# A change to a kernel

A Trainium2 kernel in raw Bass. Each change is traced through the code before it is run; then its result is given, and at the end why.

## The inputs

From the reference program:

~~~python
kernel_name = 'mk_gnn_resnorm_d2_gnn_r8_9c3471'
~~~

The reference program's inputs, by name, type and shape:

~~~text
x: float32 [6250, 256]
src: int32 [100000]
dst: int32 [100000]
edge_attr_64: float32 [100000, 64]
L0_gnn_eps: float32 []
L0_gnn_ee_w1: float32 [64, 256]
L0_gnn_ee_b1: float32 [256]
L0_gnn_ee_w2: float32 [256, 256]
L0_gnn_ee_b2: float32 [256]
L0_gnn_w1: float32 [256, 1024]
L0_gnn_b1: float32 [1024]
L0_gnn_g1: float32 [1024]
L0_gnn_be1: float32 [1024]
L0_gnn_w2: float32 [1024, 1024]
L0_gnn_b2: float32 [1024]
L0_gnn_g2: float32 [1024]
L0_gnn_be2: float32 [1024]
L0_gnn_w3: float32 [1024, 256]
L0_gnn_b3: float32 [256]
L0_gnn_bn_g: float32 [256]
L0_gnn_bn_b: float32 [256]
L1_gnn_W: float32 [256, 256]
L1_gnn_att: float32 [4, 128]
~~~

## The kernel

This version passes the check below. Parts that the changes do not touch are left out, as marked.

~~~python
from contextlib import ExitStack
import concourse.bass as bass
from concourse import mybir
ALU = mybir.AluOpType
ACT = mybir.ActivationFunctionType
AX = mybir.AxisListType
# ... lines 7 to 23 stand in the diff
TABLE = HEADS * GROW + HEADS * PARTS // 2
BIG = 2.0 ** 100
BANKS = 3
# ... lines 27 to 32 left out
COUNT_ROW = {UNIT: 1, GROUP: 3}
class Chain:
    def __init__(self, eng, sem):
        self.eng, self.sem, self.base, self.count = eng, sem, None, 0
    def note(self, ins):
        self.count += 1
        ins.then_inc(self.sem, 1)
        return self.count
    def reach(self, count):
        self.eng.wait_ge(self.sem, count if self.base is None else self.base + count)
    def step(self, ins):
        self.reach(self.note(ins))
    def enter(self):
        self.reg = self.eng.alloc_register(f"{self.sem.name}_count")
        self.eng.reg_mov(self.reg, self.count)
        self.before = self.count
    def begin(self):
        self.base, self.count = self.eng.snap(self.reg, min_val=0, max_val=MANY * 64), 0
    def end(self):
        self.eng.reg_add(self.reg, self.reg, self.count)
    def leave(self, trips):
        self.count, self.base = self.before + trips * self.count, None
class Walk:
    def __init__(self, eng, plan, name, size=UNIT):
        self.eng, self.plan, self.size = eng, plan, size
        self.row = COUNT_ROW[size]
        self.tile = eng.alloc_register(f"{name}_tile")
        self.node = eng.alloc_register(f"{name}_node")
# ... lines 61 to 64 left out
    def place(self):
        return (self.eng.snap(self.tile, min_val=0, max_val=ALL_TILES - self.size),
                self.eng.snap(self.node, min_val=0, max_val=NODE_TILES))
    def advance(self):
        eng = self.eng
        eng.reg_add(self.tile, self.tile, self.size)
        eng.reg_add(self.left, self.left, -1)
        with eng.If_eq(self.left, 0):
            eng.reg_add(self.node, self.node, 1)
            node = eng.snap(self.node, min_val=0, max_val=NODE_TILES)
            eng.reg_load(self.tile, self.plan[0:1, 0, bass.ds(node, 1)])
            eng.reg_load(self.left, self.plan[0:1, self.row, bass.ds(node, 1)])
class Rounds:
    def __init__(self, eng, plan, name, size=UNIT):
        self.eng, self.name, self.size = eng, name, size
# ... lines 80 to 88 left out
    def seen(self, sems, at, k=None):
        sem = sems[at % AHEAD] if k is None else sems[self.size * (at % AHEAD) + k]
        self.eng.wait_ge(sem, self.now[1 + at // AHEAD])
    def landed(self, sems, at, k=None):
        sem = sems[at % AHEAD] if k is None else sems[self.size * (at % AHEAD) + k]
        self.eng.wait_ge(sem, self.now[at // AHEAD] * 16)
def bass_gnn_resnorm(nc, x, srcT, dstT, dst_rows, eaT, eps, ee_w1, ee_b1, ee_w2, ee_b2, w1, b1, g1T,
                     be1T, w2, b2, g2T, be2T, w3, b3, bn_g, bn_b, gat_wT, att_src, att_dst, out):
    with ExitStack() as ctx:
        def sb(name, shape, dt=F32):
            return ctx.enter_context(nc.sbuf_tensor(name, shape, dt))
        in_phase = []
        def phase_sem(name):
            in_phase.append(nc.alloc_semaphore(name))
            return in_phase[-1]
# ... lines 104 to 107 left out
        table = nc.dram_tensor("wh_table", (NODE_TILES * P, TABLE), F32, kind="Internal").ap()
        x1_dram = nc.dram_tensor("x1_rows", (NODE_TILES * P, D), F32, kind="Internal").ap()
# ... lines 110 to 120 stand in the diff
        w3s = sb("w3s", [P, H // P, D])
        gat_w = sb("gat_w", [P, D // P, D])
        g1s, be1s = sb("g1s", [P, H // P]), sb("be1s", [P, H // P])
        g2s, be2s = sb("g2s", [P, H // P]), sb("be2s", [P, H // P])
# ... lines 125 to 130 left out
        eps2 = sb("eps2", [P, 1])
        powers = sb("powers", [P, 4])
        score_dst = sb("score_dst", [P, NODE_TILES + 1, HEADS])
        z_max = sb("z_max", [P, NODE_TILES + 1, HEADS])
        SUM0 = D + EMB + 1
        sums = sb("sums", [P, (NODE_TILES + 1) * SUM0])
        sum0 = sums[:, :].rearrange("p (b f) -> p b f", f=SUM0)
# ... lines 138 to 144 stand in the diff
                n *= s
            v = tensor[:, at[0]:at[0] + n]
            at[0] += n
            if len(shape) == 2:
                return v.rearrange("p (a b) -> p a b", b=shape[1])
# ... lines 150 to 155 stand in the diff
            dst_neg = take(arena, at, [TILE_ROWS, P])
            hi, lo = take(arena, at, [TILE_ROWS]), take(arena, at, [TILE_ROWS])
            tile_no, tile_back = take(arena, at, [TILE_ROWS]), take(arena, at, [TILE_ROWS])
# ... lines 159 to 161 left out
            firsts, counts = take(arena, at, [NODE_TILES]), take(arena, at, [NODE_TILES])
            total, wanted = take(arena, at, [1]), take(arena, at, [NODE_TILES])
# ... lines 164 to 175 stand in the diff
            def _(sp):
# ... lines 177 to 198 stand in the diff
                g.iota(tile_no, [[P, TILE_ROWS]], base=0, channel_multiplier=1,
                       allow_small_or_imprecise_dtypes=True).then_inc(made, 1)
                g.iota(base_lo, [[P, NODE_TILES]], base=0, channel_multiplier=0,
                       allow_small_or_imprecise_dtypes=True).then_inc(made, 1)
# ... lines 203 to 210 stand in the diff
                g.memset(ident[:, :], 0.0).then_inc(pool_steps, 1)
# ... lines 212 to 217 stand in the diff
            def _(dve):
                v, chain = nc.vector, Chain(dve, own_steps)
                dve.wait_ge(plan_in, 32)
                v.tensor_copy(dst_cols[:, :], cols_i)
# ... lines 222 to 246 left out
                for size, times, shift in ((UNIT, 1.0, 1), (GROUP, DIV_GROUP, 16)):
                    row = COUNT_ROW[size]
# ... lines 249 to 251 left out
                    chain.step(v.tensor_scalar(plan[0:1, row, 0:NODE_TILES], counts_i[0:1, 0:NODE_TILES], shift,
                                               None, ALU.logical_shift_right))
                    v.memset(plan[0:1, row, NODE_TILES:], MANY)
                    chain.step(v.tensor_reduce(total[0:1, :], plan[0:1, row, 0:NODE_TILES], AX.X, ALU.add))
# ... lines 256 to 284 stand in the diff
            idx_set = many("idx_set")
            block = own.enter_context(nc.Block())
            @block.sync
            def _(sp):
# ... lines 289 to 346 stand in the diff
            def _(pe):
                for s in hid_mm + sum_mm:
# ... lines 349 to 359 stand in the diff
                with pe.Fori(0, rounds.trips):
                    rounds.begin()
                    for u in range(AHEAD):
                        hidden(u + 1)
                        rounds.seen(hits_set, u)
                        rounds.seen(hid_set, u)
                        rounds.seen(sum_out, u - 2)
                        for k in range(UNIT):
                            rounds.landed(xg_in, u, k)
                            nc.tensor.matmul(ps_sum[u % 2][:, 0, 0:D], hits[:, u, k, :], xg[:, UNIT * u + k, :],
                                             start=(k == 0), stop=(k == UNIT - 1))
                            mm = nc.tensor.matmul(ps_sum[u % 2][:, 1, 0:EMB + 2], hits[:, u, k, :],
                                                  hid[:, u % 2, k, :], start=(k == 0), stop=(k == UNIT - 1))
                        mm.then_inc(sum_mm[u], 1)
                    rounds.end()
# ... lines 375 to 399 stand in the diff
                        v.tensor_tensor(to[:, 0:D + EMB].rearrange("p (a f) -> p a f", a=2),
                                        to[:, 0:D + EMB].rearrange("p (a f) -> p a f", a=2),
# ... lines 402 to 408 stand in the diff
        end_phase()
        attention(nc, locals())
        end_phase()
        output_norm(nc, locals())
def total_zero(v, chain, total):
# ... lines 414 to 426 stand in the diff
        def sem(name):
# ... lines 428 to 434 stand in the diff
        h0, hT = take(arena, at, [D]), take(arena, at, [KD, P])
        a1, a2 = take(arena, at, [H]), take(arena, at, [H])
        a1T, a2T = take(arena, at, [KH, P]), take(arena, at, [KH, P])
        y, x1, x1T = take(arena, at, [D]), take(arena, at, [D]), take(arena, at, [KD, P])
# ... lines 439 to 458 left out
        def pipeline(eng, body, chain=None, last=NODE_TILES):
# ... lines 460 to 480 left out
        block = own.enter_context(nc.Block())
        @block.sync
        def _(sp):
            def body(i):
                if runs(i, 0):
                    if past(i):
                        sp.wait_ge(h0_used, i)
                    sp.dma_start(xa, rows(e["x"], i)).then_inc(xa_in, 16)
                if runs(i, 4):
                    t = i - 4
                    sp.wait_ge(x1_set, t + 1)
                    sp.dma_start(rows(e["x1_dram"], t), x1).then_inc(x1_stored, 16)
                if runs(i, 3):
                    t = i - 3
                    if past(i, 3):
                        sp.wait_ge(xc_used, t)
                    sp.dma_start(xc, rows(e["x"], t)).then_inc(xc_in, 16)
                if runs(i, 4):
                    t = i - 4
                    sp.wait_ge(parts_set, t + 1)
                    sp.dma_start(rows(e["table"], t), wh_row).then_inc(wh_stored, 16)
            pipeline(sp, body)
            sp.wait_ge(x1_stored, 16 * NODE_TILES)
            sp.wait_ge(wh_stored, 16 * NODE_TILES)
        @block.gpsimd
        def _(pool):
            g, chain = nc.gpsimd, Chain(pool, pool_steps)
            def edges(i):
                if past(i):
                    pool.wait_ge(edge_t, i)
                    pool.wait_ge(h0_used, i)
                g.tensor_tensor(edge_sum, sum0[:, bass.ds(i, 1), D:].rearrange("p a f -> p (a f)"),
# ... lines 513 to 519 stand in the diff
                chain.step(g.tensor_tensor(wh_parts[:, 0:HEADS], wh_scores, no_change, ALU.add))
                chain.step(g.tensor_tensor(rest, wh_scores, wh_parts[:, 0:HEADS], ALU.subtract))
                chain.step(g.tensor_tensor(wh_parts[:, HEADS:2 * HEADS], rest, no_change, ALU.add))
                g.tensor_tensor(wh_parts[:, 2 * HEADS:], rest, wh_parts[:, HEADS:2 * HEADS],
                                ALU.subtract).then_inc(parts_set, 1)
            def body(i):
                if runs(i, 3):
                    factors(i - 3, a2_var, mv2, a2_set)
                if runs(i, 4):
                    factors(i - 4, y_var, mvx, y_set)
                if runs(i, 1):
                    factors(i - 1, a1_var, mv1, a1_set)
                if runs(i, 4):
                    factors(i - 4, x1_var, mvx, x1_fac)
                if runs(i, -1):
                    edges(i + 1)
                if runs(i, 4):
                    parts(i - 4)
# ... lines 538 to 540 left out
        def _(pe):
            t_ = nc.tensor
            ident = e["ident"]
            def turn(to, of, n):
                for k in range(n):
                    mm = t_.transpose(to[:, k * P:(k + 1) * P], of[:, k * P:(k + 1) * P], ident[:, :])
# ... lines 547 to 657 left out
        def _(dve):
# ... lines 659 to 677 left out
            def body(i):
# ... lines 679 to 698 left out
                if runs(i, 0):
# ... lines 700 to 703 left out
                    chain.step(v.scalar_tensor_tensor(h0, xa, e["eps2"][:, 0:1],
                                                      sum0[:, bass.ds(i, 1), 0:D].rearrange("p a f -> p (a f)"),
                                                      ALU.mult, ALU.add))
                    v.scalar_tensor_tensor(h0, e["ee_b2_all"][:, :], edge_sum[:, EMB:EMB + 1], h0,
                                           ALU.mult, ALU.add).then_inc(h0_used, 1)
                if runs(i, 4):
# ... lines 710 to 714 left out
                    v.tensor_scalar(x1, y, mvx[:, 2:3], mvx[:, 3:4], ALU.mult, ALU.add).then_inc(x1_set, 1)
                if runs(i, 0):
                    dve.wait_ge(h0_used, i + 1)
                    dve.wait_ge(e_mm, i + 1)
                    v.tensor_tensor(h0, ps_e[:, 1, :], h0, ALU.add).then_inc(h_set, 1)
                if runs(i, 4):
# ... lines 721 to 729 left out
                    v.tensor_reduce(wh_scores.rearrange("p (h o) -> p h o", o=1),
                                    prod.rearrange("p (h c) -> p h c", h=HEADS), AX.X, ALU.add).then_inc(wh_set, 1)
            pipeline(dve, body, chain)
def attention(nc, env):
    e, phase_sem = env, env["phase_sem"]
    take, sums, sum1, plan = e["take"], e["sums"], e["sum1"], e["plan"]
    src_cols, dst_cols, ident = e["src_cols"], e["dst_cols"], e["ident"]
    with ExitStack() as own:
        def many(name, n=AHEAD):
            return [phase_sem(f"{name}{i}") for i in range(n)]
        def ps(name, shape, dt=F32):
            return own.enter_context(nc.psum_tensor(name, shape, dt))
        at = [e["SPARE"]]
        rows = take(sums, at, [AHEAD * GROUP * TABLE])
        rows_by_slot = rows.rearrange("p (t c) -> p t c", c=TABLE)
        whg = rows_by_slot[:, :, 0:HEADS * GROW].rearrange("p t (h c) -> p t h c", h=HEADS)
        parts = rows.bitcast(BF16).rearrange("p (t c) -> p t c", c=2 * TABLE)[:, :, 2 * HEADS * GROW:]
# ... lines 747 to 766 stand in the diff
        ps_miss = ps("ps_miss", [P, GROUP, P], BF16)
# ... lines 768 to 776 left out
        ones_set = phase_sem("g_ones")
        HALF = GROUP // 2
        PART_ROWS = GROUP * PARTS * HEADS
        steps = phase_sem("g_steps")
        block = own.enter_context(nc.Block())
# ... lines 782 to 784 left out
        def _(pool):
# ... lines 786 to 788 left out
            rounds, walk = Rounds(pool, plan, "whg", GROUP), Walk(pool, plan, "whg", GROUP)
            def prepare(p):
                u = p % AHEAD
                rounds.seen(miss_set, p - AHEAD)
                rounds.seen(half_mm, p - AHEAD)
# ... lines 794 to 800 stand in the diff
                for k in range(GROUP):
                    if k == HALF:
                        rounds.seen(att_mm, p - AHEAD)
                        g.tensor_tensor(idle, idle, idle, ALU.subtract)
                    g.indirect_dma_start(rows_by_slot[:, GROUP * u + k, :], None,
                                         e["table"], bass.IndirectOffsetOnAxis(ap=idx[u][:, k:k + 1], axis=0)
                                         ).then_inc(whg_in[GROUP * u + k], 16)
            for p in range(AHEAD):
                prepare(p)
            with pool.Fori(0, rounds.trips):
# ... lines 811 to 814 left out
            for n in range(AHEAD * GROUP):
                pool.wait_ge(whg_in[n], pool.snap(rounds.trips * 16) + 16)
        @block.scalar
        def _(act):
# ... lines 819 to 822 left out
            def hit(p):
# ... lines 824 to 826 left out
                a.activation(hits[:, slot(p), :], miss[:, slot(p, 2), :], ACT.Copy, bias=1.0,
                             scale=-1.0).then_inc(hits_set[s], 1)
                rounds.seen(turned, p)
                rounds.seen(node_mm, p - 2)
                a.activation(hitsT[:, slot(p, 2), :], ps_miss[:, :, :], ACT.Copy, bias=1.0,
                             scale=-1.0).then_inc(hitsT_set[s], 1)
            def flatten(p):
# ... lines 834 to 836 left out
                a.activation(flat[:, p % 2, 0:PART_ROWS].rearrange("p (k c) -> p k c", k=GROUP),
                             parts[:, slot(p), :], ACT.Copy).then_inc(flat_set[p % AHEAD], 1)
            def turned_parts(p):
                rounds.seen(parts_turned, p)
                rounds.seen(top_mm, p - 2, GROUP - 1)
                a.activation(partsT[0:PART_ROWS, p % 2, :], ps_parts[0:PART_ROWS, :], ACT.Copy).then_inc(
                    partsT_set[p % AHEAD], 1)
            def shrinks(p):
                rounds.seen(fall_set, p)
                rounds.seen(att_out, p - 2)
                a.activation(shrink[:, p % 2, :], fall[:, p % 2, :], ACT.Exp).then_inc(shrink_set[p % AHEAD], 1)
# ... lines 848 to 958 left out
        def _(dve):
# ... lines 960 to 986 left out
            def tops(p):
# ... lines 988 to 1008 left out
                v.tensor_tensor(fall[:, q, :], z, node_z[:, q, 0:HEADS], ALU.subtract).then_inc(fall_set[s], 1)
# ... lines 1010 to 1012 left out
            def exponents(p):
# ... lines 1014 to 1019 left out
                v.tensor_scalar(zp[:, slot(p, 2), :], ze, 0.0, None, ALU.min).then_inc(zp_set[p % AHEAD], 1)
            def accumulate(p, node):
# ... lines 1022 to 1024 left out
                to = sum1[:, bass.ds(node, 1), :].rearrange("p a (h c) -> p (a h) c", h=HEADS)
                for h in range(HEADS):
                    ins = v.scalar_tensor_tensor(to[:, h, :], to[:, h, :], shrink[:, p % 2, h:h + 1],
                                                 ps_sum[p % 2][:, h, :], ALU.mult, ALU.add)
                ins.then_inc(att_out[p % AHEAD], 1)
            def part(p):
                if p >= 1:
                    exponents(p - 1)
                node = tops(p)
# ... lines 1034 to 1048 left out
def output_norm(nc, env):
    e, phase_sem, take, sum1 = env, env["phase_sem"], env["take"], env["sum1"]
# ... lines 1051 to 1097 stand in the diff
                    body(2 * j + q, q, j)
# ... lines 1099 to 1143 stand in the diff
    import concourse.bacc as bacc
    from concourse.bass_utils import run_bass_kernel_spmd
# ... lines 1146 to 1170 left out
    for name, v in arrays.items():
        v = np.ascontiguousarray(v)
        fed[f"in_{name}"] = v
        args.append(nc.dram_tensor(f"in_{name}", v.shape, mybir.dt.from_np(v.dtype), kind="ExternalInput").ap())
# ... lines 1175 to 1178 left out
~~~

## The check

Each version is built for the chip and then run in the instruction-level simulator with its race detector on. The run must end, and the outputs must be finite and agree with the reference within bounds. A version can fail by a data race, a semaphore race, a deadlock, NaN or inf, wrong values, a read of memory that it has not written, or a refusal by the build. The simulator fills memory that was never written with NaN and refuses most reads of bytes that still belong to an earlier tile.

## Change 1, to the kernel above

~~~diff
--- before.py
+++ after.py
@@ -7,17 +7,20 @@
 F32 = mybir.dt.float32
 I32 = mybir.dt.int32
 BF16 = mybir.dt.bfloat16
+F32R = mybir.dt.float32r
 P = 128
 N_NODES, N_EDGES = 6250, 100000
 D, EDIM, EMB, H = 256, 64, 256, 1024
 HEADS, C = 4, 64
 NODE_TILES = -(-N_NODES // P)
 EDGE_TILES = -(-N_EDGES // P)
+BATCH = 7
 UNIT = 2
 AHEAD = 4
 GROUP = 6
 PAD_TILES = 2 * AHEAD * GROUP
 ALL_TILES = EDGE_TILES + PAD_TILES
+B_HIGH, B_LOW = 64, 96
 TILE_ROWS = -(-EDGE_TILES // P)
 GROW = C + 1
 PARTS = 3
@@ -110,11 +113,12 @@
         plan = sb("plan", [1, 5, NODE_TILES + 1], I32)
         src_cols = sb("src_cols", [P, ALL_TILES], I32)
         dst_cols = sb("dst_cols", [P, ALL_TILES])
-        node_base = sb("node_base", [P, NODE_TILES + 1, GROUP])
+        node_base = sb("node_base", [P, NODE_TILES + 1])
         iota_row = sb("iota_row", [P, P])
         ident = sb("ident", [P, P])
         ident_bf = sb("ident_bf", [P, P], BF16)
-        ee_w1b = sb("ee_w1b", [EDIM + 1, EMB])
+        ee_whl = sb("ee_whl", [P, EMB], F32R)
+        ee_whb = sb("ee_whb", [P, EMB], F32R)
         ee_w2s = sb("ee_w2s", [P, 2, D])
         w1s = sb("w1s", [P, D // P, H])
         w2s = sb("w2s", [P, H // P, H])
@@ -138,7 +142,11 @@
         SUM1 = HEADS * GROW
         sum1 = sums[:, 0:(NODE_TILES + 1) * SUM1].rearrange("p (b f) -> p b f", f=SUM1)
         SPARE = (NODE_TILES + 1) * SUM1
-        arena = sb("arena", [P, 7000])
+        ARENA = 7000
+        def phase_arena(own, columns=ARENA):
+            arenas.append(f"arena{len(arenas)}")
+            return own.enter_context(nc.sbuf_tensor(arenas[-1], [P, columns], F32))
+        arenas = []
         def take(tensor, at, shape):
             n = 1
             for s in shape:
@@ -150,6 +158,10 @@
             if len(shape) == 3:
                 return v.rearrange("p (a b c) -> p a b c", b=shape[1], c=shape[2])
             return v
+        first = ExitStack()
+        arena = phase_arena(first)
+        at_raw = [ARENA - 2 * EMB]
+        ee_w1_raw, ee_b1_raw = take(arena, at_raw, [EMB]), take(arena, at_raw, [EMB])
         with ExitStack() as own:
             at = [0]
             dst_f = take(arena, at, [TILE_ROWS, P])
@@ -164,12 +176,21 @@
             counts_i = own.enter_context(nc.sbuf_tensor("counts_i", [1, NODE_TILES + 1], I32))
             rows_i = sums[:, ALL_TILES:ALL_TILES + TILE_ROWS * P].bitcast(I32).rearrange("p (c e) -> p c e", e=P)
             cols_i = sums[:, 0:ALL_TILES].bitcast(I32)
-            plan_in, loaded = phase_sem("plan_in"), phase_sem("loaded")
+            plan_in, loaded, weights_in = phase_sem("plan_in"), phase_sem("loaded"), phase_sem("weights_in")
             made = phase_sem("made")
             ranged = phase_sem("ranged")
             reduced = phase_sem("reduced")
             own_steps, pool_steps = phase_sem("plan_steps"), phase_sem("const_steps")
+            iota_made = phase_sem("iota_made")
+            POOL_ZEROS = ALL_TILES + TILE_ROWS * P
+            ACT_ZEROS = sums.shape[1] - (sums.shape[1] - POOL_ZEROS) // 2 // P * P
             block = own.enter_context(nc.Block())
+            @block.scalar
+            def _(act):
+                act.wait_ge(iota_made, 1)
+                to = sums[:, ACT_ZEROS:].rearrange("p (n e) -> p n e", e=P)
+                nc.scalar.activation(to, iota_row[:, :].rearrange("p (o e) -> p o e", o=1).to_broadcast(
+                    [P, to.shape[1], P]), ACT.Copy, scale=0.0)
             def every_partition(row, n):
                 return row.rearrange("(o n) -> o n", o=1).to_broadcast([P, n])
             @block.sync
@@ -177,22 +198,20 @@
                 sp.dma_start(rows_i[:, :, :], dst_rows).then_inc(plan_in, 16)
                 sp.dma_start(cols_i, dstT).then_inc(plan_in, 16)
                 sp.dma_start(src_cols[:, :], srcT).then_inc(loaded, 16)
-                sp.dma_start(ee_w1b[0:EDIM, :], ee_w1).then_inc(loaded, 16)
-                sp.dma_start(ee_w1b[EDIM:EDIM + 1, :], ee_b1.rearrange("(o n) -> o n", o=1)).then_inc(loaded, 16)
-                n = 3
+                for q in range(2):
+                    sp.dma_start(ee_w1_raw[q * EDIM:(q + 1) * EDIM, :], ee_w1).then_inc(loaded, 16)
+                for row in (B_HIGH, B_LOW):
+                    sp.dma_start(ee_b1_raw[row:row + 1, :], ee_b1.rearrange("(o n) -> o n", o=1)).then_inc(loaded, 16)
+                sp.dma_start(self_row[:, 0:EMB], every_partition(ee_b1, EMB)).then_inc(loaded, 16)
+                sp.dma_start(eps2[:, :], every_partition(eps, 1)).then_inc(loaded, 16)
+                sp.wait_ge(loaded, 16 * 7)
                 for to, of in [(ee_w2s, ee_w2), (w1s, w1), (w2s, w2), (w3s, w3), (gat_w, gat_wT)]:
-                    sp.dma_start(to[:, :, :], of.rearrange("(k p) n -> p k n", p=P)).then_inc(loaded, 16)
-                    n += 1
+                    sp.dma_start(to[:, :, :], of.rearrange("(k p) n -> p k n", p=P)).then_inc(weights_in, 16)
                 for to, of in [(g1s, g1T), (be1s, be1T), (g2s, g2T), (be2s, be2T)]:
-                    sp.dma_start(to[:, :], of).then_inc(loaded, 16)
-                    n += 1
+                    sp.dma_start(to[:, :], of).then_inc(weights_in, 16)
                 for to, of in [(b1_all, b1), (b2_all, b2), (ee_b2_all, ee_b2), (b3_all, b3),
                                (bn_g_all, bn_g), (bn_b_all, bn_b), (att_s, att_src), (att_d, att_dst)]:
-                    sp.dma_start(to[:, :], every_partition(of, to.shape[1])).then_inc(loaded, 16)
-                    n += 1
-                sp.dma_start(self_row[:, 0:EMB], every_partition(ee_b1, EMB)).then_inc(loaded, 16)
-                sp.dma_start(eps2[:, :], every_partition(eps, 1)).then_inc(loaded, 16)
-                sp.wait_ge(loaded, 16 * (n + 2))
+                    sp.dma_start(to[:, :], every_partition(of, to.shape[1])).then_inc(weights_in, 16)
             @block.gpsimd
             def _(pool):
                 g = nc.gpsimd
@@ -203,8 +222,8 @@
                 g.iota(base_hi, [[P, NODE_TILES]], base=P - 1, channel_multiplier=0,
                        allow_small_or_imprecise_dtypes=True).then_inc(made, 1)
                 g.iota(iota_row[:, :], [[1, P]], base=0, channel_multiplier=0,
-                       allow_small_or_imprecise_dtypes=True)
-                g.iota(node_base[:, :, :], [[P, NODE_TILES + 1], [0, GROUP]], base=0, channel_multiplier=0,
+                       allow_small_or_imprecise_dtypes=True).then_inc(iota_made, 1)
+                g.iota(node_base[:, :], [[P, NODE_TILES + 1]], base=0, channel_multiplier=0,
                        allow_small_or_imprecise_dtypes=True)
                 for n, c in enumerate((LN_EPS, -0.5, -1.0, 0.0)):
                     g.memset(powers[:, n:n + 1], c)
@@ -212,6 +231,7 @@
                 pool.wait_ge(pool_steps, 1)
                 g.affine_select(out=ident[:, :], in_=ident[:, :], compare_op=ALU.not_equal, fill=1.0, base=0,
                                 pattern=[[-1, P]], channel_multiplier=1)
+                g.memset(sums[:, POOL_ZEROS:ACT_ZEROS], 0.0)
                 pool.wait_ge(ranged, 1)
                 g.partition_all_reduce(ranges_all, ranges, P, bass.bass_isa.ReduceOp.max).then_inc(reduced, 1)
             @block.vector
@@ -256,29 +276,42 @@
                     chain.step(v.tensor_scalar(counts_i[0:1, 0:1], total[0:1, :], float(AHEAD - 1), None, ALU.add))
                     chain.step(v.tensor_scalar(plan[0:1, row + 1, 0:1], counts_i[0:1, 0:1], 2, None,
                                                ALU.logical_shift_right))
-                v.memset(sum0, 0.0)
+                v.memset(sums[:, 0:POOL_ZEROS], 0.0)
         with ExitStack() as own:
+            split_steps = phase_sem("split_steps")
             block = own.enter_context(nc.Block())
             @block.vector
             def _(dve):
-                v = nc.vector
+                v, chain = nc.vector, Chain(dve, split_steps)
+                v.memset(ee_whb[EDIM:, :].bitcast(F32), 0.0)
+                v.tensor_copy(ee_whb[0:EDIM, :], ee_w1_raw[0:EDIM, :])
+                chain.step(v.tensor_copy(ee_whl[:, :], ee_w1_raw))
+                v.tensor_tensor(ee_whl[EDIM:, :], ee_w1_raw[EDIM:, :], ee_whl[EDIM:, :].bitcast(F32), ALU.subtract)
+                high, low = slice(B_HIGH, B_HIGH + 1), slice(B_LOW, B_LOW + 1)
+                v.tensor_copy(ee_whb[high, :], ee_b1_raw[high, :])
+                chain.step(v.tensor_copy(ee_whb[low, :], ee_b1_raw[low, :]))
+                v.tensor_tensor(ee_whb[low, :], ee_b1_raw[low, :], ee_whb[low, :].bitcast(F32), ALU.subtract)
                 v.tensor_scalar(self_row[:, 0:EMB], self_row[:, 0:EMB], 0.0, None, ALU.max)
                 v.memset(self_row[:, EMB:], 1.0)
                 v.tensor_scalar(eps2[:, :], eps2[:, :], 2.0, None, ALU.add)
                 v.tensor_copy(ident_bf[:, :], ident[:, :])
+        first.close()
         with ExitStack() as own:
-            at = [0]
+            arena, at = phase_arena(own, ARENA - 2 * 2 * UNIT * P), [0]
             xg = take(arena, at, [AHEAD * UNIT, D])
             hid = take(arena, at, [2, UNIT, (EMB + 2)])
             ea = take(arena, at, [AHEAD, UNIT * P])
+            ea_high, ea_low = [own.enter_context(nc.sbuf_tensor(name, [P, 2, UNIT * P], F32R))
+                               for name in ("ea_high", "ea_low")]
             hits = take(arena, at, [AHEAD, UNIT, P])
-            rel = take(arena, at, [AHEAD, UNIT])
+            rel = take(arena, at, [2, UNIT])
             idx = [own.enter_context(nc.sbuf_tensor(f"idx{u}", [P, UNIT], I32)) for u in range(AHEAD)]
             ps_hid = [own.enter_context(nc.psum_tensor(f"ps_hid{i}", [P, UNIT, EMB], F32)) for i in range(2)]
             ps_sum = [own.enter_context(nc.psum_tensor(f"ps_sum{i}", [P, 2, 512], F32)) for i in range(2)]
             def many(name, n=AHEAD):
                 return [phase_sem(f"{name}{i}") for i in range(n)]
-            ea_in, xg_in = many("ea_in"), many("xg_in", AHEAD * UNIT)
+            ea_in, xg_in = [many("ea_in"), many("ea_in_again")], many("xg_in", AHEAD * UNIT)
+            high_set, low_set = many("high_set"), many("low_set")
             rel_set, hits_set = many("rel_set"), many("hits_set")
             hid_mm, hid_set, sum_mm, sum_out = many("hid_mm"), many("hid_set"), many("sum_mm"), many("sum_out")
             ones_set = phase_sem("ones_set")
@@ -289,58 +322,73 @@
                 rounds, walk = Rounds(sp, plan, "ea"), Walk(sp, plan, "ea")
                 def load(p):
                     tile, _ = walk.place()
-                    rounds.seen(hid_mm, p - AHEAD)
-                    sp.dma_start(ea[0:EDIM, p % AHEAD, :], eaT[:, bass.ds(tile * P, UNIT * P)]).then_inc(
-                        ea_in[p % AHEAD], 16)
+                    rounds.seen(low_set, p - AHEAD)
+                    for q in range(2):
+                        sp.dma_start(ea[q * EDIM:(q + 1) * EDIM, p % AHEAD, :],
+                                     eaT[:, bass.ds(tile * P, UNIT * P)]).then_inc(ea_in[q][p % AHEAD], 16)
                     walk.advance()
                 load(0)
+                load(1)
                 with sp.Fori(0, rounds.trips):
                     rounds.begin()
                     for u in range(AHEAD):
-                        load(u + 1)
+                        load(u + 2)
                     rounds.end()
+                sp.wait_ge(weights_in, 16 * 17)
             @block.gpsimd
             def _(pool):
                 g = nc.gpsimd
-                for s in rel_set + idx_set:
+                for s in idx_set:
                     pool.sem_inc(s, 1)
                 rounds, walk = Rounds(pool, plan, "xg"), Walk(pool, plan, "xg")
-                def prepare(p):
-                    u = p % AHEAD
+                def index(p):
+                    tile, _ = walk.place()
                     rounds.seen(sum_mm, p - AHEAD)
-                    tile, node = walk.place()
-                    g.tensor_copy(idx[u][:, :], src_cols[:, bass.ds(tile, UNIT)]).then_inc(idx_set[u], 1)
-                    g.tensor_tensor(rel[:, u, :], dst_cols[:, bass.ds(tile, UNIT)],
-                                    node_base[:, bass.ds(node, 1), 0:UNIT].rearrange("p a b -> p (a b)"),
-                                    ALU.subtract).then_inc(rel_set[u], 1)
+                    g.tensor_copy(idx[p % AHEAD][:, :], src_cols[:, bass.ds(tile, UNIT)]).then_inc(
+                        idx_set[p % AHEAD], 1)
+                def gather(p):
                     rounds.seen(idx_set, p)
                     walk.advance()
                     for k in range(UNIT):
-                        g.indirect_dma_start(xg[:, UNIT * u + k, :], None, x,
-                                             bass.IndirectOffsetOnAxis(ap=idx[u][:, k:k + 1], axis=0)
-                                             ).then_inc(xg_in[UNIT * u + k], 16)
-                prepare(0)
+                        g.indirect_dma_start(xg[:, UNIT * (p % AHEAD) + k, :], None, x,
+                                             bass.IndirectOffsetOnAxis(ap=idx[p % AHEAD][:, k:k + 1], axis=0)
+                                             ).then_inc(xg_in[UNIT * (p % AHEAD) + k], 16)
+                index(0)
+                walk.advance()
+                index(1)
+                gather(0)
                 with pool.Fori(0, rounds.trips):
                     rounds.begin()
                     for u in range(AHEAD):
-                        prepare(u + 1)
+                        index(u + 2)
+                        gather(u + 1)
                     rounds.end()
                 for k in range(UNIT):
                     pool.wait_ge(xg_in[k], pool.snap(rounds.trips * 16) + 16)
             @block.scalar
             def _(act):
-                for s in hid_set:
+                for s in hid_set + high_set:
                     act.sem_inc(s, 1)
                 rounds = Rounds(act, plan, "hid")
+                def high(p):
+                    for q in range(2):
+                        rounds.landed(ea_in[q], p)
+                    rounds.seen(hid_mm, p - 2)
+                    rounds.seen(low_set, p - 2)
+                    nc.scalar.activation(ea_high[:, p % 2, :], ea[:, p % AHEAD, :], ACT.Copy).then_inc(
+                        high_set[p % AHEAD], 1)
                 def relu(p):
                     rounds.seen(hid_mm, p)
                     rounds.seen(sum_mm, p - 2)
                     nc.scalar.activation(hid[:, p % 2, :, 0:EMB], ps_hid[p % 2][:, :, :],
                                          ACT.Relu).then_inc(hid_set[p % AHEAD], 1)
+                high(0)
+                high(1)
                 relu(0)
                 with act.Fori(0, rounds.trips):
                     rounds.begin()
                     for u in range(AHEAD):
+                        high(u + 2)
                         relu(u + 1)
                     rounds.end()
             @block.tensor
@@ -349,11 +397,15 @@
                     pe.sem_inc(s, 1)
                 rounds = Rounds(pe, plan, "mm")
                 def hidden(p):
-                    rounds.landed(ea_in, p)
+                    rounds.seen(high_set, p)
+                    rounds.seen(low_set, p)
                     rounds.seen(hid_set, p - 2)
                     for k in range(UNIT):
-                        mm = nc.tensor.matmul(ps_hid[p % 2][:, k, :], ea[0:EDIM + 1, p % AHEAD, k * P:(k + 1) * P],
-                                              ee_w1b[:, :], start=True, stop=True)
+                        tile = slice(k * P, (k + 1) * P)
+                        nc.tensor.matmul(ps_hid[p % 2][:, k, :], ea_high[:, p % 2, tile], ee_whl[:, :],
+                                         start=True, stop=False)
+                        mm = nc.tensor.matmul(ps_hid[p % 2][:, k, :], ea_low[:, p % 2, tile], ee_whb[:, :],
+                                              start=False, stop=True)
                     mm.then_inc(hid_mm[p % AHEAD], 1)
                 pe.wait_ge(ones_set, 1)
                 hidden(0)
@@ -375,25 +427,44 @@
             @block.vector
             def _(dve):
                 v = nc.vector
-                for s in hits_set + sum_out:
+                for s in hits_set + sum_out + low_set + rel_set:
                     dve.sem_inc(s, 1)
                 v.memset(hid[:, :, :, EMB:EMB + 1], 1.0)
                 v.memset(hid[:, :, :, EMB + 1:EMB + 2], 0.0)
-                v.memset(ea[EDIM:EDIM + 1, :, :], 1.0).then_inc(ones_set, 1)
+                v.memset(ea_low[EDIM:, :, :].bitcast(F32), 1.0).then_inc(ones_set, 1)
                 rounds, walk = Rounds(dve, plan, "sum"), Walk(dve, plan, "sum")
+                before = dve.alloc_register("node_before")
+                def low(p):
+                    rounds.seen(high_set, p)
+                    rounds.seen(hid_mm, p - 2)
+                    v.tensor_tensor(ea_low[0:EDIM, p % 2, :], ea[0:EDIM, p % AHEAD, :],
+                                    ea_high[0:EDIM, p % 2, :].bitcast(F32), ALU.subtract).then_inc(
+                                        low_set[p % AHEAD], 1)
                 def compare(p):
+                    rounds.seen(hits_set, p - 2)
+                    tile, node = walk.place()
+                    v.tensor_tensor(rel[:, p % 2, :], dst_cols[:, bass.ds(tile, UNIT)],
+                                    node_base[:, bass.ds(node, 1)].to_broadcast([P, UNIT]),
+                                    ALU.subtract).then_inc(rel_set[p % AHEAD], 1)
+                    node_before = dve.snap(before, min_val=0, max_val=NODE_TILES)
+                    dve.reg_mov(before, walk.node)
                     rounds.seen(rel_set, p)
                     rounds.seen(sum_mm, p - AHEAD)
                     for k in range(UNIT):
-                        ins = v.tensor_scalar(hits[:, p % AHEAD, k, :], iota_row[:, :], rel[:, p % AHEAD, k:k + 1],
+                        ins = v.tensor_scalar(hits[:, p % AHEAD, k, :], iota_row[:, :], rel[:, p % 2, k:k + 1],
                                               None, ALU.is_equal)
                     ins.then_inc(hits_set[p % AHEAD], 1)
+                    walk.advance()
+                    return node_before
+                dve.reg_mov(before, 0)
+                low(0)
+                low(1)
                 compare(0)
                 with dve.Fori(0, rounds.trips):
                     rounds.begin()
                     for u in range(AHEAD):
-                        compare(u + 1)
-                        _, node = walk.place()
+                        node = compare(u + 1)
+                        low(u + 2)
                         rounds.seen(sum_mm, u)
                         rounds.seen(sum_out, u - 1)
                         to = sum0[:, bass.ds(node, 1), :].rearrange("p a f -> p (a f)")
@@ -402,7 +473,6 @@
                                         ps_sum[u % 2][:, :, 0:EMB], ALU.add)
                         v.tensor_tensor(to[:, D + EMB:], to[:, D + EMB:], ps_sum[u % 2][:, 1, EMB:EMB + 1],
                                         ALU.add).then_inc(sum_out[u], 1)
-                        walk.advance()
                     rounds.end()
         end_phase()
         node_mlp(nc, locals())
@@ -414,13 +484,15 @@
     chain.step(v.memset(total[0:1, :], 0.0))
     return total[0:1, :]
 def norm_factors(g, chain, mv, powers):
-    chain.step(g.tensor_tensor(mv[:, 2:3], mv[:, 1:2], powers[:, 0:1], ALU.add))
-    g.tensor_tensor(mv[:, 3:4], mv[:, 0:1], powers[:, 2:3], ALU.mult)
-    chain.step(g.tensor_tensor(mv[:, 2:3], mv[:, 2:3], powers[:, 1:2], ALU.pow))
-    return g.tensor_tensor(mv[:, 3:4], mv[:, 3:4], mv[:, 2:3], ALU.mult)
+    mean, var, scale, shift = [mv[:, :, c:c + 1].rearrange("p n o -> p (n o)") for c in range(4)]
+    eps, root, minus = [powers[:, c:c + 1].to_broadcast([P, mv.shape[1]]) for c in range(3)]
+    chain.step(g.tensor_tensor(scale, var, eps, ALU.add))
+    g.tensor_tensor(shift, mean, minus, ALU.mult)
+    chain.step(g.tensor_tensor(scale, scale, root, ALU.pow))
+    return g.tensor_tensor(shift, shift, scale, ALU.mult)
 def node_mlp(nc, env):
     e, phase_sem = env, env["phase_sem"]
-    arena, take, sum0 = e["arena"], e["take"], e["sum0"]
+    take, sum0 = e["take"], e["sum0"]
     KH, KD = H // P, D // P
     STEPS = 5
     with ExitStack() as own:
@@ -428,7 +500,7 @@
             return phase_sem(name)
         def ps(name, shape):
             return own.enter_context(nc.psum_tensor(name, shape, F32))
-        at = [0]
+        arena, at = e["phase_arena"](own), [0]
         edge_sum = take(arena, at, [EMB + 1])
         edge_sumT = take(arena, at, [KD, P])
         xa, xc = take(arena, at, [D]), take(arena, at, [D])
@@ -513,7 +585,7 @@
                                 e["self_row"][:, :], ALU.add).then_inc(edge_set, 1)
             def factors(t, aggregated, mv, done):
                 pool.wait_ge(aggregated, t + 1)
-                norm_factors(g, chain, mv, e["powers"]).then_inc(done, 1)
+                norm_factors(g, chain, mv.rearrange("p (n c) -> p n c", n=1), e["powers"]).then_inc(done, 1)
             def parts(t):
                 no_change = e["powers"][:, 3:4].to_broadcast([P, HEADS])
                 pool.wait_ge(wh_set, t + 1)
@@ -747,20 +819,20 @@
         hits = take(sums, at, [AHEAD * GROUP, P])
         hitsT = take(sums, at, [2 * GROUP, P])
         assert at[0] <= sums.shape[1]
-        at = [0]
-        miss = take(e["arena"], at, [GROUP * P]).bitcast(BF16).rearrange("p (g n) -> p g n", n=P)
-        rel = take(e["arena"], at, [AHEAD, GROUP])
-        ones = take(e["arena"], at, [GROUP * HEADS * P // 2]).bitcast(BF16).rearrange("p (g n) -> p g n", n=P)
-        minus_big = take(e["arena"], at, [P // 2]).bitcast(BF16)
-        flat = take(e["arena"], at, [P]).bitcast(BF16).rearrange("p (g n) -> p g n", n=P)
-        partsT = take(e["arena"], at, [P]).bitcast(BF16).rearrange("p (g n) -> p g n", n=P)
-        where = take(e["arena"], at, [GROUP, HEADS])
-        idle = take(e["arena"], at, [1])
-        tile_top = take(e["arena"], at, [GROUP, HEADS])
-        top, zt = take(e["arena"], at, [HEADS]), take(e["arena"], at, [HEADS])
-        node_z = take(e["arena"], at, [2, 2 * HEADS])
-        fall, shrink = take(e["arena"], at, [2, HEADS]), take(e["arena"], at, [2, HEADS])
-        ze, zp = take(e["arena"], at, [GROUP, HEADS]), take(e["arena"], at, [2 * GROUP, HEADS])
+        arena, at = e["phase_arena"](own), [0]
+        miss = take(arena, at, [GROUP * P]).bitcast(BF16).rearrange("p (g n) -> p g n", n=P)
+        rel = take(arena, at, [AHEAD, GROUP])
+        ones = take(arena, at, [GROUP * HEADS * P // 2]).bitcast(BF16).rearrange("p (g n) -> p g n", n=P)
+        minus_big = take(arena, at, [P // 2]).bitcast(BF16)
+        flat = take(arena, at, [P]).bitcast(BF16).rearrange("p (g n) -> p g n", n=P)
+        partsT = take(arena, at, [P]).bitcast(BF16).rearrange("p (g n) -> p g n", n=P)
+        where = take(arena, at, [GROUP, HEADS])
+        idle = take(arena, at, [1])
+        tile_top = take(arena, at, [GROUP, HEADS])
+        top, zt = take(arena, at, [HEADS]), take(arena, at, [HEADS])
+        node_z = take(arena, at, [2, 2 * HEADS])
+        fall, shrink = take(arena, at, [2, HEADS]), take(arena, at, [2, HEADS])
+        ze, zp = take(arena, at, [GROUP, HEADS]), take(arena, at, [2 * GROUP, HEADS])
         idx = [own.enter_context(nc.sbuf_tensor(f"gidx{u}", [P, GROUP], I32)) for u in range(AHEAD)]
         ps_top = [ps(f"ps_top{i}", [P, HEADS, P]) for i in range(BANKS)]
         ps_parts = ps("ps_parts", [P, P], BF16)
@@ -794,14 +866,14 @@
                 tile, node = walk.place()
                 g.tensor_copy(idx[u][:, :], src_cols[:, bass.ds(tile, GROUP)]).then_inc(idx_set[u], 1)
                 g.tensor_tensor(rel[:, u, :], dst_cols[:, bass.ds(tile, GROUP)],
-                                e["node_base"][:, bass.ds(node, 1), :].rearrange("p a b -> p (a b)"),
+                                e["node_base"][:, bass.ds(node, 1)].to_broadcast([P, GROUP]),
                                 ALU.subtract).then_inc(rel_set[u], 1)
                 rounds.seen(idx_set, p)
                 walk.advance()
                 for k in range(GROUP):
                     if k == HALF:
                         rounds.seen(att_mm, p - AHEAD)
-                        g.tensor_tensor(idle, idle, idle, ALU.subtract)
+                        g.tensor_tensor(idle, e["powers"][:, 0:1], e["powers"][:, 0:1], ALU.add)
                     g.indirect_dma_start(rows_by_slot[:, GROUP * u + k, :], None,
                                          e["table"], bass.IndirectOffsetOnAxis(ap=idx[u][:, k:k + 1], axis=0)
                                          ).then_inc(whg_in[GROUP * u + k], 16)
@@ -1051,47 +1123,50 @@
     with ExitStack() as own:
         def sem(name):
             return phase_sem(name)
-        at = [0]
-        arena = e["arena"]
-        x1 = take(arena, at, [2, D])
-        den = take(arena, at, [HEADS])
-        low, high = take(arena, at, [2, D]), take(arena, at, [2, D])
-        res, st, mv = take(arena, at, [2, D]), take(arena, at, [6]), take(arena, at, [2, 4])
+        arena, at = e["phase_arena"](own), [0]
+        den, st = take(arena, at, [BATCH * HEADS]), take(arena, at, [BATCH, 6])
+        mv = take(arena, at, [2, BATCH, 4])
+        wide = [e["SPARE"]]
+        x1, res = take(e["sums"], wide, [2, BATCH, D]), take(e["sums"], wide, [2, BATCH, D])
+        low, high = take(e["sums"], wide, [BATCH * D]), take(e["sums"], wide, [BATCH * D])
         idle = take(arena, at, [1])
         x1_in = [sem("x1_in0"), sem("x1_in1")]
         stored = [sem("stored0"), sem("stored1")]
         low_set, exp_set, var_set, res_set, normed, steps, pool_steps = [
             sem(f"f_{n}") for n in "low exp var res normed steps pool_steps".split()]
         out, x1_dram = e["out"], e["x1_dram"]
-        PAIRS = -(-NODE_TILES // 2)
+        BATCHES = NODE_TILES // BATCH
+        PAIRS = -(-BATCHES // 2)
         block = own.enter_context(nc.Block())
+        def batch(dram, i):
+            return dram[bass.ds(i * BATCH * P, BATCH * P), :].rearrange("(t p) d -> p t d", p=P)
         @block.sync
         def _(sp):
             def load(i, q):
-                sp.dma_start(x1[:, q, :], x1_dram[bass.ds(i * P, P), :]).then_inc(x1_in[q], 16)
+                sp.dma_start(x1[:, q, :, :], batch(x1_dram, i)).then_inc(x1_in[q], 16)
             def store(i, q):
                 sp.wait_ge(normed, i + 1)
-                sp.dma_start(out[bass.ds(i * P, P), :], res[:, q, :]).then_inc(stored[q], 16)
+                sp.dma_start(batch(out, i), res[:, q, :, :]).then_inc(stored[q], 16)
             load(0, 0)
             load(1, 1)
-            with sp.Fori(0, NODE_TILES // 2 - 1) as j:
-                j = sp.snap(j, min_val=0, max_val=NODE_TILES // 2 - 2)
+            with sp.Fori(0, BATCHES // 2 - 1) as j:
+                j = sp.snap(j, min_val=0, max_val=BATCHES // 2 - 2)
                 for q in range(2):
                     store(2 * j + q, q)
                     load(2 * j + 2 + q, q)
-            store(NODE_TILES - 3, 0)
-            load(NODE_TILES - 1, 0)
-            store(NODE_TILES - 2, 1)
-            store(NODE_TILES - 1, 0)
+            store(BATCHES - 3, 0)
+            load(BATCHES - 1, 0)
+            store(BATCHES - 2, 1)
+            store(BATCHES - 1, 0)
             sp.wait_ge(stored[0], 16 * PAIRS)
-            sp.wait_ge(stored[1], 16 * (NODE_TILES - PAIRS))
+            sp.wait_ge(stored[1], 16 * (BATCHES - PAIRS))
         def halves(eng, body, chain=None):
             for q in range(2):
                 body(q, q, 0)
             if chain:
                 chain.enter()
-            with eng.Fori(1, NODE_TILES // 2) as j:
-                j = eng.snap(j, min_val=1, max_val=NODE_TILES // 2 - 1)
+            with eng.Fori(1, BATCHES // 2) as j:
+                j = eng.snap(j, min_val=1, max_val=BATCHES // 2 - 1)
                 if chain:
                     chain.begin()
                 for q in range(2):
@@ -1099,45 +1174,53 @@
                 if chain:
                     chain.end()
             if chain:
-                chain.leave(NODE_TILES // 2 - 1)
-            body(NODE_TILES - 1, 0, NODE_TILES // 2)
+                chain.leave(BATCHES // 2 - 1)
+            body(BATCHES - 1, 0, BATCHES // 2)
         @block.gpsimd
         def _(pool):
             g, chain = nc.gpsimd, Chain(pool, pool_steps)
             def body(i, q, j):
                 pool.wait_ge(var_set, i + 1)
-                norm_factors(g, chain, mv[:, q, :], e["powers"]).then_inc(res_set, 1)
+                norm_factors(g, chain, mv[:, q, :, :], e["powers"]).then_inc(res_set, 1)
             halves(pool, body, chain)
         @block.scalar
         def _(act):
             def body(i, q, j):
                 act.wait_ge(low_set, i + 1)
-                nc.scalar.activation(low[:, q, :], low[:, q, :], ACT.Exp).then_inc(exp_set, 1)
+                nc.scalar.activation(low, low, ACT.Exp).then_inc(exp_set, 1)
                 act.wait_ge(res_set, i + 1)
-                nc.scalar.activation(res[:, q, :], res[:, q, :], ACT.Identity, bias=mv[:, q, 3:4],
-                                     scale=mv[:, q, 2:3]).then_inc(normed, 1)
+                for n in range(BATCH):
+                    ins = nc.scalar.activation(res[:, q, n, :], res[:, q, n, :], ACT.Identity,
+                                               bias=mv[:, q, n, 3:4], scale=mv[:, q, n, 2:3])
+                ins.then_inc(normed, 1)
             halves(act, body)
         @block.vector
         def _(dve):
             v, chain = nc.vector, Chain(dve, steps)
             def body(i, q, j):
-                s = sum1[:, bass.ds(i, 1), :].rearrange("p a (h c) -> p (a h) c", h=HEADS)
+                s = sum1[:, bass.ds(i * BATCH, BATCH), :].rearrange("p a (h c) -> p (a h) c", h=HEADS)
                 chain.step(v.tensor_scalar(den, s[:, :, C:GROW].rearrange("p h c -> p (h c)"), DEN_EPS, None,
                                            ALU.add))
                 chain.step(v.reciprocal(den, den))
-                hq = high[:, q, :].rearrange("p (h c) -> p h c", h=HEADS)
-                chain.step(v.tensor_tensor(hq, s[:, :, 0:C], den.rearrange("p (h c) -> p h c", c=1).to_broadcast(
-                    [P, HEADS, C]), ALU.mult))
-                v.tensor_scalar(low[:, q, :], high[:, q, :], 0.0, None, ALU.min).then_inc(low_set, 1)
+                chain.step(v.tensor_tensor(high.rearrange("p (h c) -> p h c", c=C), s[:, :, 0:C],
+                                           den.rearrange("p (h c) -> p h c", c=1).to_broadcast(
+                                               [P, BATCH * HEADS, C]), ALU.mult))
+                v.tensor_scalar(low, high, 0.0, None, ALU.min).then_inc(low_set, 1)
                 dve.wait_ge(x1_in[q], (j + 1) * 16)
                 if not isinstance(i, int) or i >= 2:
                     dve.wait_ge(stored[q], j * 16)
-                chain.step(v.scalar_tensor_tensor(res[:, q, :], high[:, q, :], 0.0, x1[:, q, :], ALU.max, ALU.add))
+                row = res[:, q, :, :].rearrange("p t d -> p (t d)")
+                chain.step(v.scalar_tensor_tensor(row, high, 0.0, x1[:, q, :, :].rearrange("p t d -> p (t d)"),
+                                                  ALU.max, ALU.add))
                 dve.wait_ge(exp_set, i + 1)
-                chain.step(v.scalar_tensor_tensor(res[:, q, :], low[:, q, :], -1.0, res[:, q, :], ALU.add, ALU.add))
-                chain.step(v.bn_stats(st, res[:, q, :]))
+                chain.step(v.scalar_tensor_tensor(row, low, -1.0, row, ALU.add, ALU.add))
+                for n in range(BATCH):
+                    ins = v.bn_stats(st[:, n, :], res[:, q, n, :])
+                chain.step(ins)
                 v.memset(idle, 0.0)
-                v.bn_aggr(mv[:, q, 0:2], st).then_inc(var_set, 1)
+                for n in range(BATCH):
+                    ins = v.bn_aggr(mv[:, q, n, 0:2], st[:, n, :])
+                ins.then_inc(var_set, 1)
             halves(dve, body, chain)
 def kernel(**inputs):
     import numpy as np
~~~

### Trace

1. Hunks in order.
- Constants: `F32R`, `BATCH = 7`, `B_HIGH, B_LOW = 64, 96`.
- `node_base` becomes 2-D; `ee_w1b` becomes F32R `ee_whl`, `ee_whb`.
- The shared `arena` becomes `phase_arena`, one tensor per phase; raw edge weights sit in columns 6488 to 7000 of `arena0`.
- Plan block: `weights_in`, `iota_made`; zeroing of `sums` split over DVE, Pool and ScalarE.
- Split block: high and low weight parts, `split_steps`.
- Edge phase: `ea_high`, `ea_low` (two slots), `ea_in[0..1]`, `high_set`, `low_set`; `rel` moves to DVE; Pool gets `index` and `gather`; two matmuls per `ps_hid` tile.
- `norm_factors` batched; `node_mlp` and `attention` take fresh arenas; `idle` rewritten.
- `output_norm` handles 7 tiles per batch in `sums` from `SPARE`.

2. Sizes. NODE_TILES = 49, EDGE_TILES = 782, TILE_ROWS = 7, ALL_TILES = 830. `sums` has 50 × 513 = 25650 columns. POOL_ZEROS = 830 + 896 = 1726; (25650 − 1726) // 2 = 11962, // 128 × 128 = 11904, so ACT_ZEROS = 13746. The three ranges are disjoint and cover `sums`. `rows_i` and `cols_i` lie below 1726, which DVE clears where the old `memset(sum0)` stood. ScalarE reads `iota_row` behind `act.wait_ge(iota_made, 1)`.

3. Loads. `loaded` counts srcT, two `ee_w1`, two `ee_b1` rows, `self_row`, `eps2`: 7 DMAs, matching `16 * 7`, a full count. `weights_in` counts 5 + 4 + 8 = 17, matching `16 * 17`, waited at the end of the edge phase's SP stream, before `node_mlp` reads those tensors.

4. Split block. `memset(ee_whb[EDIM:])` and then `tensor_copy(ee_whb[high, :], ...)` both write row 64; the `chain.step` on the `ee_whl` copy lies between them on DVE. Each subtract reads its copy behind a `chain.step`. Two-input operands start on equal partitions (64 and 64, 96 and 96, and 0 and 0 in `low`). `ee_b1_raw` is read only at rows 64 and 96, both loaded. The memsets write F32R tensors through `.bitcast(F32)`; whether the builder accepts such bytes as F32R matmul operands, the Trainium skill does not say.

5. Product. `ea_high` holds the high part on both halves, `ee_whl` is [W high; W low], giving ea_hi·W. `ea_low` is [ea low; ones], `ee_whb` is [W high; b high at row 64, b low at row 96, zeros elsewhere], giving ea_lo·W_hi + b. In `ps_hid` (one 2 KiB bank), group k = 0 finishes before the `start=True` of k = 1 clears the bits, and matmuls complete in program order, as the Trainium skill, "TensorE: Matmul & The Clock Gate", states.

6. Edge arena: 7000 − 1024 = 5976 columns; takes are 2048 + 1032 + 1024 + 1024 + 4 = 5132. The 4 KiB removed equals `ea_high` plus `ea_low`; `node_base` shrinks 1000 bytes, the weights grow 1024.

7. The `seen` arithmetic. With `now[j]` read as trip + j (lines 80 to 88 are left out) and a pre-increment of 1, `seen(s, p)` in trip t asks for t + 1 + p // AHEAD. For p − AHEAD at p = 0 that is `now[0]` = 0, met at once; this does not fit a pre-increment, so the value must be one higher: `seen(high_set, 0)` has to exceed the pre-increment 1, hence `now[j]` = t + j + 1. Check: `landed(ea_in, 0)` asks `now[0] * 16` = 16, one DMA; `seen(…, −2)` asks `now[0]` = 1, the pre-increment. The largest `at` is u + 2 = 5, index 2, already reached by `hidden(4)`.

8. Deadlock question. Prologue: load 0, 1 → high 0, 1 → low 0, 1 → hidden(0) → relu(0). Trip 0, u = 0: `high(2)` needs `load(2)`, `hid_mm` 0, `low_set` 0, all met. PE runs hidden(1), then sum 0 needing `hits_set` 0, `hid_set` 0, `xg_in` of gather(0). DVE runs compare(1), low(2), then waits for `sum_mm` 0. u = 1: `high(3)` needs hidden(1); `relu(2)` needs hidden(2) and sum 0; hidden(2) needs low(2), issued before DVE's wait. No cycle appears. The `ea` slot is rewritten behind `seen(low_set, p - AHEAD)`, which implies `high` too; `ea_high`, `ea_low` and `rel` slots are guarded by `hid_mm`, `low_set` and `hits_set` at p − 2. With T trips, the last load is 4T + 1 and `high(4T + 1)` waits for it.

9. Pool walk. `index(0)` places position 0, `walk.advance()`, `index(1)` places 1, `gather(0)` advances to 2, `index(2)` places 2, `gather(1)` advances to 3: each index matches. `idx[p % 4]` is rewritten behind `sum_mm` p − 4, whose matmuls waited on `xg_in`. Is the `xg` slot guarded? `gather(p)` follows `index(p)` and its wait. The last gather is 4T, slot 0, count 16T + 16, the closing wait. On DVE, `compare(u + 1)` returns the snapshot of `before` taken ahead of `reg_mov`, the node of position u, which the sum needs.

10. Fresh arenas. Attention's `idle` line was the read of an unwritten cell and now reads `powers`. The first writes of `ones`, `where` and part of the `node_mlp` scratch are in left-out lines. `ps_miss` transposes and `partsT[0:PART_ROWS]` show no read beyond written rows in the printed lines.

11. `output_norm`. BATCHES = 7, PAIRS = 4. SP loop j = 0, 1 stores 0 to 3 and loads 2 to 5; the tail stores 4, loads 6, stores 5 and 6. `stored[0]` gets 4, `stored[1]` 3; both waits match. `halves` runs 0, 1, then j = 1, 2, then body(6, 0, 3) waiting `x1_in[0]` ≥ 64. Space: 13000 + 3584 + 3584 + 1792 + 1792 = 23752 ≤ 25650.

12. Single buffers there. `low` is rewritten in body i + 1 after `wait_ge(exp_set, i + 1)` and the stepped read. `st`: `bn_aggr` of batch i reads it, the `bn_stats` of i + 1 follow several `chain.step` waits. `mv[:, q]` is rewritten at i + 2 behind `stored[q]`, which follows `normed`. `high` is read by the `min` and the stepped `max`, before the next write. In `norm_factors`, the unstepped write of `shift` precedes the stepped `pow`, and the final multiply follows that wait; each Q7 core keeps its own partitions.

13. `memset(ea_low[EDIM:])` shares no partitions with `low`'s writes to 0:64, and PE waits `ones_set`.

14. Weighing. No certain fault shows in counts, slots, ranges or values. Open risks: F32R handling by the builder, unseen reads of fresh arenas, and `sums` bytes in 1726 onward written by Pool and ScalarE. The riskiest new access is the rewrite of `ea_high[:, p % 2]` while PE and DVE read it, closed by `rounds.seen(hid_mm, p - 2)` and `rounds.seen(low_set, p - 2)`. The forecast is a pass.

Verdict before the run: it passes the check (chance of passing: 62 in 100).

### Result

The version passed the check.

## Why change 1 passed

A near version read memory that it had not written, or went out of bounds:

~~~text
RuntimeError: Attempt to read data for sbuf tensor arena3 (id: 48) accessed memory that's potentially conflicting with
  - arena2 (line 148, 
~~~

From that version to this one:

~~~diff
--- before.py
+++ after.py
@@ -874,5 +874,5 @@
                     if k == HALF:
                         rounds.seen(att_mm, p - AHEAD)
-                        g.tensor_tensor(idle, idle, idle, ALU.subtract)
+                        g.tensor_tensor(idle, e["powers"][:, 0:1], e["powers"][:, 0:1], ALU.add)
                     g.indirect_dma_start(rows_by_slot[:, GROUP * u + k, :], None,
                                          e["table"], bass.IndirectOffsetOnAxis(ap=idx[u][:, k:k + 1], axis=0)
~~~

The change replaces the one shared `arena` with a new tensor per phase, so each phase must write a byte under its own tensor's name before reading it. The rule comes from the check and the message: the simulator refuses most reads of bytes that still belong to an earlier tensor.

`phase_arena` names the tensors in call order: plan `arena0`, edge phase `arena1`, `node_mlp` `arena2`, `attention` `arena3`. The message names a read of `arena3` that conflicts with `arena2`, that is, attention reading what `node_mlp` left.

The near version kept `g.tensor_tensor(idle, idle, idle, ALU.subtract)`, with `idle = take(arena, at, [1])` now cut from `arena3`. No printed line of `attention` writes `idle` before that read, and this is the only line that differs between the two versions. In the earlier passing kernel the same line was protected by the shared tensor: `idle` lay in `e["arena"]`, whose low columns earlier phases had filled under that same name.

The line that keeps this version right is `g.tensor_tensor(idle, e["powers"][:, 0:1], e["powers"][:, 0:1], ALU.add)`: it only writes `idle`, and reads `powers`, which the plan block sets with `g.memset(powers[:, n:n + 1], c)`. No printed line uses the value of `idle`, so harm on a chip is unlikely (not run). The pass settles nothing about F32R rounding on a chip.

The trace in hindsight. Step 10 named the deciding place, but worded it loosely: in the kernel above the old `idle` line read bytes that the shared arena had already filled, and it becomes the read of an unwritten cell only with a fresh arena, as in the near version. The line now reads `powers`. Steps 3, 8, 9 and 11 closed the semaphore counts, which recount as given.

Step 7 inferred `now[j]` = t + j + 1 from left-out lines; step 10 rested on left-out first writes of `ones`, `where` and part of the `node_mlp` scratch. The result settles, for the build and the simulator only, that memsets of F32R operands through `.bitcast(F32)` are accepted, that no other fresh-arena byte is read early in a way that the simulator refuses, and that the three-engine zeroing of `sums` does not race.

To carry over. When a shared scratch tensor is replaced by a fresh tensor per phase, list every slice taken from it and find its first write under the new name, including dummy or spacer instructions that name their output as an input.
